# A change to a kernel

A Trainium2 kernel in raw Bass. Each change is traced through the code before it is run; then its result is given, and at the end why.

## The inputs

From the reference program:

~~~python
kernel_name = 'mk_adj_ffn_d2_adj_r2_8b69b6'
~~~

The reference program's inputs, by name, type and shape:

~~~text
x: float32 [32, 256, 128]
adj: float32 [256, 256]
L0_gnn_bias_in: float32 [256, 128]
L0_gnn_bias_out: float32 [256, 128]
L0_gnn_gate_w_in: float32 [128, 1]
L0_gnn_gate_b_in: float32 [256, 1]
L0_gnn_gate_w_out: float32 [128, 1]
L0_gnn_gate_b_out: float32 [256, 1]
L0_gnn_loop_gate: float32 [128, 1]
L0_ffn_U_i: float32 [128, 128]
L0_ffn_V_i: float32 [128, 128]
L0_ffn_b_i: float32 [128]
L0_ffn_U_f: float32 [128, 128]
L0_ffn_V_f: float32 [128, 128]
L0_ffn_b_f: float32 [128]
L0_ffn_U_c: float32 [128, 128]
L0_ffn_V_c: float32 [128, 128]
L0_ffn_b_c: float32 [128]
L0_ffn_U_o: float32 [128, 128]
L0_ffn_V_o: float32 [128, 128]
L0_ffn_b_o: float32 [128]
L1_gnn_W1: float32 [256, 128]
L1_gnn_b1: float32 [256]
L1_gnn_g1: float32 [256]
L1_gnn_be1: float32 [256]
L1_gnn_W2: float32 [128, 256]
L1_gnn_b2: float32 [128]
L1_gnn_g2: float32 [128]
L1_gnn_be2: float32 [128]
L1_ffn_Wg: float32 [128, 8]
L1_ffn_bg: float32 [8]
L1_ffn_W1: float32 [8, 128, 512]
L1_ffn_b1: float32 [8, 512]
L1_ffn_W2: float32 [8, 512, 128]
L1_ffn_b2: float32 [8, 128]
~~~

## The kernel

This version passes the check below. Parts that the changes do not touch are left out, as marked.

~~~python
from contextlib import ExitStack
import concourse.bass as bass
from concourse import mybir
F32 = mybir.dt.float32
BF16 = mybir.dt.bfloat16
F16 = mybir.dt.float16
I32 = mybir.dt.int32
U32 = mybir.dt.uint32
ALU = mybir.AluOpType
ACT = mybir.ActivationFunctionType
AX = mybir.AxisListType
B, N, D = 32, 256, 128
P = 128
C = N // P
TILES = C * B
Q = 4
GROUPS = TILES // Q
BANK = Q * P
H1 = 256
HC = H1 // P
E, F = 8, 512
J = F // P
GATES = 3
STEPS = BANK // B
BLOCKS = N // STEPS
EPS = 1e-5
RSQRT_MAGIC = float(0x5F3759DF)
NEWTON = 3
TOP = 2
# ... lines 30 to 35 stand in the diff
U = 3
ROUNDS = [n // U for n in SLOTS]
TABLE = max(SLOTS) + 2 * U - 1
AGG_1 = 0
CHAIN = 6 + 2 + 3 * NEWTON + 1
FINISH_1 = AGG_1 + 2 * B + 3
NORM_1 = FINISH_1 + CHAIN + 1
X2_2 = N // C + 2
# ... lines 44 to 58 left out
assert FIRST[SB] == TILES and all(n % U == 0 and n // U >= 4 for n in SLOTS)
def build(nc, x, adj, bias_in, bias_out, gate_w_in, gate_b_in, gate_w_out, gate_b_out, loop_gate,
          U_i, V_i, b_i, U_c, V_c, b_c, U_o, V_o, b_o, W1, b1, g1, be1, W2, b2, g2, be2,
# ... lines 62 to 65 left out
    with ctx:
# ... lines 67 to 70 left out
        rows = sb("rows", [P, TILES, D])
        nrm = sb("nrm", [P, TILES, D])
        cols = sb("cols", [P, TILES * P])
        hid = sb("hid", [P, HC * TILES * P])
# ... lines 75 to 81 left out
        w1e = of_hid(E * F)
        w2e = of_hid(E * F)
        b1e = of_hid(E * F)
        b2e = of_hid(E * D)
        h_pre = of_hid(U * F).rearrange("p (u f) -> p u f", u=U)
        h_T = of_hid(U * F).rearrange("p (u f) -> p u f", u=U)
        zeros = hid[:, (N + 1) * B:(N + 1) * B + SLOTS[0] * D]
        at = (N + 1) * B + SLOTS[0] * D
# ... lines 90 to 93 left out
        picked = [mem[:, a:a + TOP * n * D].rearrange("p (k g d) -> p k g d", k=TOP, g=n)
                  for mem, a, n in zip((cols, cols, nrm_flat, nrm_flat), (0, TOP * SIZES[0] * D, 0,
                                       TOP * SIZES[2] * D), SIZES)]
        x_slots, y_slots = ([nc.dram_tensor(f"{v}_slots{n}", (SLOTS[n] * P, D), F32, kind="Internal").ap()
                             for n in range(SB)] for v in "xy")
# ... lines 99 to 108 left out
        gates = sb("gates", [P, 4, TILES])
# ... lines 110 to 124 left out
        wg_sb = sb("wg_sb", [P, E])
        bg_sb = sb("bg_sb", [P, E])
        stats = sb("stats", [P, TILES, 6])
        bst = sb("bst", [P, HC + 1, GROUPS, 6])
        tmp = sb("tmp", [P, 4, TILES])
        rstd = sb("rstd", [P, TILES])
        nmr = sb("nmr", [P, TILES])
# ... lines 132 to 135 left out
        work = sb("work", [P, 2, Q, D])
# ... lines 137 to 141 left out
        logit = sb("logit", [P, TILES, E])
        m1 = sb("m1", [P, TILES])
        m2 = sb("m2", [P, TILES])
        pos = sb("pos", [P, E])
        x_in = sb("x_in", [P, U, D])
        x_T = sb("x_T", [P, U, D])
        y_out = sb("y_out", [P, U, D])
        before = sb("before", [P, P], BF16)
        all_ones = sb("all_ones", [P, P], BF16)
        mark = sb("mark", [P, TILES * E], BF16)
        ends = sb("ends", [P, 3, SB * E])
        iends = sb("iends", [P, SB * E], I32)
        slot = sb("slot", [P, TOP, TILES], U32)
        tile_no = sb("tile_no", [1, max(SLOTS)])
        expert = sb("expert", [1, SB, TABLE], I32)
# ... lines 157 to 162 stand in the diff
        ld_lstm = sem("ld_lstm")
        ld_bn = sem("ld_bn")
        ld_small = sem("ld_small")
        ld_moe = sem("ld_moe")
        zeros_set = sem("zeros_set")
        slots_zeroed = sem("slots_zeroed")
        marked = sem("marked")
        ranked = sem("ranked")
        slots_done = sem("slots_done")
        experts_known = sem("experts_known")
        scattered = [sem(f"scattered{n}") for n in range(SB)]
        x_loaded = [sem(f"x_loaded{n}") for n in range(U)]
# ... lines 175 to 182 left out
        y_stored = [sem(f"y_stored{n}") for n in range(U)]
        picked_done = [sem(f"picked{n}") for n in range(SB)]
# ... lines 185 to 187 left out
        consts = sem("consts")
        dch = sem("dch")
# ... lines 190 to 194 left out
        nrm_v = [sem(f"nrm_v{n}") for n in range(4)]
# ... lines 196 to 247 left out
        lg = sem("lg")
# ... lines 249 to 253 left out
        def _(sp):
# ... lines 255 to 274 left out
            sp.dma_start(b1e, mb1.rearrange("(a e) f -> a (e f)", a=1).to_broadcast([P, E * F])).then_inc(ld_moe, 16)
            sp.dma_start(b2e, mb2.rearrange("(a e) d -> a (e d)", a=1).to_broadcast([P, E * D])).then_inc(ld_moe, 16)
            def load(n, t, u):
                sp.dma_start(x_in[:, u, :], x_slots[n][bass.ds(t * P, P), :]).then_inc(x_loaded[u], 16)
            def store_rows(q):
                sp.wait_ge(mix_done, Q * (q + 1))
                c, b0 = q // 8, Q * (q % 8)
                sp.dma_start(out_v[:, c, b0:b0 + Q, :],
                             rows[:, Q * q:Q * q + Q, :]).then_inc(stored, 16)
            def first_loads(n):
                sp.wait_ge(scattered[n], 16 * TOP * SIZES[n])
                for t in range(U):
                    if n:
                        sp.wait_ge(x_turned, sum(SLOTS[:n]) - U + t + 1)
# ... lines 289 to 291 left out
            for n in range(SB):
                def step(i):
                    for u in range(U):
                        t = U * i + u
                        if not (isinstance(i, int) and i == ROUNDS[n] - 1):
                            sp.wait_ge(x_turned, base + t + 1)
                            load(n, t + U, u)
                        if not (isinstance(i, int) and t < 2):
                            sp.wait_ge(y_done, base + t - 1)
                            v = (u - 2) % U
                            sp.dma_start(y_slots[n][bass.ds((t - 2) * P, P), :],
                                         y_out[:, v, :]).then_inc(y_stored[v], 16)
                staged(sp, ROUNDS[n], step)
                if n + 1 < SB:
                    first_loads(n + 1)
                for t in (SLOTS[n] - 2, SLOTS[n] - 1):
                    sp.wait_ge(y_done, base + t + 1)
                    sp.dma_start(y_slots[n][t * P:(t + 1) * P, :],
                                 y_out[:, t % U, :]).then_inc(y_stored[t % U], 16)
                base += SLOTS[n]
# ... lines 312 to 315 left out
        def _(pool):
            nc.gpsimd.memset(ident[:, :], 0.0).then_inc(consts, 1)
            nc.gpsimd.memset(hs[:, 0, :], 0.0).then_inc(consts, 1)
            nc.gpsimd.memset(ones_bf[:, :], 1.0).then_inc(consts, 1)
            nc.gpsimd.memset(h_zero[:, :], 0.0).then_inc(consts, 1)
            nc.gpsimd.memset(cell[:, :], 0.0).then_inc(consts, 1)
            nc.gpsimd.iota(pos[:, :], [[-1, E]], base=E, channel_multiplier=0,
                           allow_small_or_imprecise_dtypes=True).then_inc(consts, 1)
            pool.wait_ge(consts, 1)
# ... lines 325 to 327 left out
            nc.gpsimd.memset(before[:, :], 0.0).then_inc(consts, 1)
            nc.gpsimd.memset(all_ones[:, :], 1.0).then_inc(consts, 1)
            nc.gpsimd.memset(expert[:, :, :], 0).then_inc(consts, 1)
            nc.gpsimd.iota(tile_no[:, :], [[1, max(SLOTS)]], base=0, channel_multiplier=0,
                           allow_small_or_imprecise_dtypes=True).then_inc(consts, 1)
            pool.wait_ge(consts, 8)
            nc.gpsimd.affine_select(out=before[:, :], in_=before[:, :], compare_op=ALU.is_ge, fill=1.0,
                                    base=0, pattern=[[-1, P]], channel_multiplier=1).then_inc(consts, 1)
            pool.wait_ge(gate_done, 1)
            pool.wait_ge(nrm_s[0], GROUPS // 2)
            pool.wait_ge(nrm_v[0], GROUPS // 2)
            steps_ = 0
            for b in range(0, B, 8):
                w, w2 = msg[:, b:b + 8, :], msg2[:, :, :]
                def gate(k):
                    return gates[:, k, B + b:B + b + 8].unsqueeze(2).to_broadcast([P, 8, D])
                def bias(v):
                    return v[:, 1, :].unsqueeze(1).to_broadcast([P, 8, D])
                for out_, a, g in ((w, bias(bout_sb), gate(1)), (w2, bias(bin_sb), gate(0)), (w, w, w2),
                                   (w2, nrm[:, B + b:B + b + 8, :], gate(2)), (w, w, w2)):
# ... lines 348 to 363 stand in the diff
                for u in range(U):
                    pool.wait_ge(y_stored[u], 16 * sum(ROUNDS[:n + 1]))
                for g in range(SIZES[n]):
                    for k in range(TOP):
                        nc.gpsimd.indirect_dma_start(
                            picked[n][:, k, g, :], None, y_slots[n],
                            bass.IndirectOffsetOnAxis(ap=slot[:, k, FIRST[n] + g:FIRST[n] + g + 1], axis=0)
                        ).then_inc(picked_done[n], 16)
        def cols_view(c, i, by_time):
            if not by_time:
                return cols[:, BANK * (i + 8 * c):BANK * (i + 8 * c + 1)]
            v = cols[:, :].rearrange("p (t b) -> p b t", b=B)
            return v[:, Q * i:Q * (i + 1), c * P:(c + 1) * P]
        def load_experts(eng, regs, n, i):
            eng.load(regs, expert[0:1, n, bass.ds(U * i, 2 * U - 1)])
            return [eng.snap(r, min_val=0, max_val=E - 1) for r in regs]
        @block.scalar
        def _(act):
            act.dma_start(a_rows[:, :, :], adj.rearrange("(c p) m -> p c m", p=P)).then_inc(ld_adj, 16)
            for k, w in enumerate((gate_w_in, gate_w_out, loop_gate)):
                act.dma_start(gw[:, k:k + 1], w).then_inc(ld_gnn, 16)
            for k, w in enumerate((gate_b_in, gate_b_out)):
                act.dma_start(gb[:, k, :], w.rearrange("(c p) a -> p (c a)", p=P),
# ... lines 387 to 396 left out
            for k, v in enumerate((b1, g1, be1)):
# ... lines 398 to 401 left out
            act.dma_start(wg_sb[:, :], Wg).then_inc(ld_small, 16)
            act.dma_start(bg_sb[:, :], bg.rearrange("(a n) -> a n", a=1).to_broadcast([P, E])).then_inc(ld_small, 16)
            def normalise(n, first=0, groups=GROUPS, copied=False, by_time=False):
                act.wait_ge(stat_done[n], 1)
                for q in range(first + 1, first + groups + 4 * copied, 2):
                    if q < first + groups:
                        for g in range(Q * q, Q * (q + 1)):
                            last = nc.scalar.activation(
                                (nrm_1 if n == 1 else nrm)[:, g, :], rows[:, g, :], ACT.Identity,
                                bias=nmr[:, g:g + 1], scale=rstd[:, g:g + 1])
                        last.then_inc(nrm_s[n], 1)
                    if copied and q >= 4:
                        act.wait_ge(tp[n], q - 3)
                        o, v = cols_view(0, q - 4, by_time), ps[:, 4 + (q - 4) % 4, :]
                        nc.scalar.copy(o, v.rearrange("p (b t) -> p b t", b=Q) if by_time else v
                                       ).then_inc(tp_s[n], 1)
            normalise(0, copied=True)
            act.wait_ge(gate_ps, 1)
            act.wait_ge(half_bias, 1)
            lgates = ps[:, 2, 0:3 * TILES].rearrange("p (g k) -> p k g", k=3)
# ... lines 422 to 428 left out
            for c in range(1):
                def scaled_bias(i):
                    for u in range(2):
                        if c or not isinstance(i, int):
                            act.wait_ge(s1_free, 8 * c + 2 * i + (u - 1))
                        for t in range(Q):
                            g = c * B + 2 * Q * i + (Q * u + t)
# ... lines 436 to 439 left out
            normalise(1, groups=GROUPS // 2, copied=True, by_time=True)
            def between(t):
                for start, base, ready, done in ((NORM_1, B, stat_done[4], fill_nrm),
                                                 (NORM_2, 0, stat_done[5], late_nrm)):
                    if start <= t < start + B // 2:
# ... lines 445 to 449 left out
                        last.then_inc(done, 1)
# ... lines 451 to 469 left out
            for q in range(-1, GROUPS):
                if q + 2 < GROUPS and q % 2:
                    act.wait_ge(ga, q + 3)
                    nc.scalar.copy(cols[:, BANK * (q + 2):BANK * (q + 3)], ps[:, 4 + (q + 2) % 4, :]).then_inc(ga_s, 1)
# ... lines 474 to 490 left out
            nc.scalar.activation(m2[:, :], m2[:, :], ACT.Exp).then_inc(lg_exp, 1)
# ... lines 492 to 496 left out
            def gelu_of(tg, v, first):
                act.wait_ge(turned, tg + 1)
                if not first:
# ... lines 500 to 502 left out
            for n in range(SB):
                copy_x(base, 0, n == 0)
                def step(i):
                    for u in range(U):
                        t = U * i + u
                        peel = isinstance(i, int)
                        if not (peel and t == SLOTS[n] - 1):
                            copy_x(base + t + 1, (u + 1) % U, peel and n == 0 and t < 2)
                        if not (peel and t == 0):
                            gelu_of(base + t - 1, (u - 1) % U, peel and n == 0 and t < 4)
                staged(act, ROUNDS[n], step)
                gelu_of(base + SLOTS[n] - 1, (SLOTS[n] - 1) % U, False)
                base += SLOTS[n]
        @block.vector
        def _(dve):
            chain = [0]
            def link(ins, times=1):
                chain[0] += times
                ins.then_inc(dch, 1)
                dve.wait_ge(dch, chain[0])
            def rsqrt_step(k, y, v, t):
# ... lines 524 to 526 left out
                if k == 1:
                    return nc.vector.tensor_scalar(y.bitcast(I32), t.bitcast(I32), -1.0, RSQRT_MAGIC,
                                                   ALU.mult, ALU.add)
                if k % 3 == 2:
                    return nc.vector.scalar_tensor_tensor(out=t, in0=y, scalar=-0.5, in1=y,
                                                          op0=ALU.mult, op1=ALU.mult)
                if k % 3 == 0:
                    return nc.vector.tensor_tensor(t, t, v, ALU.mult)
                return nc.vector.scalar_tensor_tensor(out=y, in0=t, scalar=1.5, in1=y,
                                                      op0=ALU.add, op1=ALU.mult)
# ... lines 537 to 539 left out
            def row_stats_step(k, g0, g1):
                me, qe = stats[:, g0:g1, 1], stats[:, g0:g1, 2]
                mo, qo = stats[:, g0:g1, 4], stats[:, g0:g1, 5]
                a, b, v, m = (tmp[:, n, g0:g1] for n in range(4))
                if k == 0:
                    return nc.vector.tensor_tensor(a, me, mo, ALU.subtract)
                if k == 1:
                    return nc.vector.tensor_tensor(b, qe, qo, ALU.add)
                if k == 2:
                    return nc.vector.tensor_tensor(a, a, a, ALU.mult)
                if k == 3:
                    return nc.vector.tensor_scalar(b, b, 1.0 / D, EPS, ALU.mult, ALU.add)
                if k == 4:
                    return nc.vector.scalar_tensor_tensor(out=v, in0=a, scalar=0.25, in1=b,
                                                          op0=ALU.mult, op1=ALU.add)
                if k == 5:
                    return nc.vector.tensor_tensor(m, me, mo, ALU.add)
                if k < CHAIN - 1:
                    return rsqrt_step(k - 6, rstd[:, g0:g1], v, a)
                return nc.vector.scalar_tensor_tensor(out=nmr[:, g0:g1], in0=m, scalar=-0.5,
                                                      in1=rstd[:, g0:g1], op0=ALU.mult, op1=ALU.mult)
            def row_stats(n, g0=0, g1=TILES):
                for k in range(CHAIN - 1):
# ... lines 563 to 569 stand in the diff
                            last = nc.vector.tensor_scalar(
                                (nrm_1 if n == 1 else nrm)[:, g, :], rows[:, g, :], rstd[:, g:g + 1],
                                nmr[:, g:g + 1], ALU.mult, ALU.add)
                        last.then_inc(nrm_v[n], 1)
                    if copied and q >= 4:
                        dve.wait_ge(tp[n], q - 3)
# ... lines 576 to 581 stand in the diff
                link(last)
            for n in range(8):
                dve.wait_ge(ld_x[n], 16)
                for g in range(8 * n, 8 * n + 8):
                    last = nc.vector.bn_stats(stats[:, g, :], rows[:, g, :])
            link(last)
            row_stats(0)
            dve.wait_ge(ld_gnn, 16 * 7)
            nc.vector.tensor_scalar(gbh[:, :, :], gb[:, :, :], 0.5, None, ALU.mult).then_inc(half_bias, 1)
            normalise(0, copied=True)
# ... lines 592 to 601 left out
            link(nc.vector.tensor_reduce(small[:, 0:2], s_rows[:, :, :], AX.X, ALU.add))
            link(nc.vector.tensor_reduce(small[:, 2:4], a_T[:, :, :], AX.X, ALU.add))
            for c in range(C):
                link(nc.vector.tensor_tensor(work[:, 0, c, :], a_rows[:, c, c * P:(c + 1) * P],
                                             ident[:, :], ALU.mult))
            link(nc.vector.tensor_reduce(small[:, 4:6], work[:, 0, 0:2, :], AX.X, ALU.add))
            link(nc.vector.tensor_tensor(small[:, 0:2], small[:, 0:2], small[:, 2:4], ALU.add))
            link(nc.vector.tensor_tensor(small[:, 0:2], small[:, 0:2], small[:, 4:6], ALU.subtract))
            rsqrt(small[:, 6:8], small[:, 0:2], small[:, 8:10])
            for c in range(C):
                last = nc.vector.tensor_scalar(s_rows[:, c, :], s_rows[:, c, :], small[:, 6 + c:7 + c],
                                               None, ALU.mult)
            last.then_inc(s_scaled, 1)
            dve.wait_ge(ld_lstm, 16 * 9)
            for k, half in enumerate((0.5, 1.0, 0.5)):
                nc.vector.tensor_scalar(Ux[:, k, :], Ux[:, k, :], half, None, ALU.mult)
                nc.vector.tensor_scalar(Vx[:, k, :], Vx[:, k, :], 0.5 * half, None, ALU.mult)
                last = nc.vector.tensor_scalar(bl[0:1, k * P:(k + 1) * P], bl[0:1, k * P:(k + 1) * P],
                                               half, None, ALU.mult)
            link(last)
            def split(parts, whole, rest):
                link(nc.vector.tensor_copy(parts[0], whole))
                link(nc.vector.tensor_tensor(rest, whole, parts[0], ALU.subtract))
                link(nc.vector.tensor_copy(parts[1], rest))
                link(nc.vector.tensor_tensor(rest, rest, parts[1], ALU.subtract))
# ... lines 627 to 632 left out
            for c in range(C):
                last = nc.vector.tensor_scalar(ah_T[:, c, :], ps[:, 3, c * N:(c + 1) * N],
                                               small[:, 6 + c:7 + c], None, ALU.mult)
            last.then_inc(prep_used, 1)
            dve.wait_ge(gate_th, 1)
            link(nc.vector.tensor_scalar(gates[:, 0:3, :], gates[:, 0:3, :], 0.5, 0.5, ALU.mult, ALU.add))
# ... lines 639 to 641 left out
            for c in range(1):
                def messages(i):
                    at = 8 * c + 2 * i
                    dve.wait_ge(s1_act, at + 2)
                    w = [work[:, t // Q, t % Q, :] for t in range(2 * Q)]
                    gs = [c * B + 2 * Q * i + t for t in range(2 * Q)]
# ... lines 648 to 677 left out
            dve.wait_ge(consts, 6)
            def between(t):
                j = (t - AGG_1 - 2) // 2
                even = (t - AGG_1) % 2 == 0
                if even and 0 <= j < B:
# ... lines 683 to 685 left out
                    nc.vector.scalar_tensor_tensor(out=msg[:, j, :], in0=ps[:, 6 + j % 2, 0:D],
                                                   scalar=gates[:, 3, B + j:B + j + 1], in1=msg[:, j, :],
                                                   op0=ALU.mult, op1=ALU.add).then_inc(fill_msg, 1)
# ... lines 689 to 698 left out
                for start, g0, done, links in ((FINISH_1, B, stat_done[4], 0),
                                               (FINISH_2, 0, stat_done[5], CHAIN)):
                    k = t - start
                    if 0 <= k < CHAIN:
                        dve.wait_ge(fill_chain, links + k + 1)
                        row_stats_step(k, g0, g0 + B).then_inc(done if k == CHAIN - 1 else fill_chain, 1)
# ... lines 705 to 722 left out
            def steps(i):
                for s in range(2 * STEPS):
                    t = 2 * STEPS * i + s
                    nc.vector.scalar_tensor_tensor(out=hc[:, :], in0=hs[:, bass.ds(t, 1), :].rearrange("p a b -> p (a b)"),
                                                   scalar=0.5, in1=cell[:, :], op0=ALU.mult,
                                                   op1=ALU.mult).then_inc(c_done, 1)
                    between(t)
                    dve.wait_ge(t_ig, t + 1)
                    nc.vector.scalar_tensor_tensor(out=ig[:, :], in0=T[:, 0, :], scalar=1.0, in1=T[:, 1, :],
                                                   op0=ALU.add, op1=ALU.mult).then_inc(c_done, 1)
# ... lines 733 to 736 left out
                    nc.vector.scalar_tensor_tensor(out=h_hi[:, :], in0=T[:, 2, :],
                                                   scalar=1.0, in1=tc[:, :], op0=ALU.add,
                                                   op1=ALU.mult).then_inc(hi_done, 1)
                    nc.vector.scalar_tensor_tensor(out=hs[:, t + 1, :], in0=T[:, 2, :],
                                                   scalar=1.0, in1=tc[:, :], op0=ALU.add,
                                                   op1=ALU.mult).then_inc(h_done, 1)
                    dve.wait_ge(h_done, t + 1)
                    nc.vector.tensor_tensor(h_lo[:, :], hs[:, t + 1, :], h_hi[:, :],
                                            ALU.subtract).then_inc(lo_done, 1)
            for i in range(BLOCKS // 2):
                steps(i)
            with dve.Fori(0, GROUPS // 8) as i:
                for u in range(4):
                    dve.wait_ge(tp[2], 4 * i + (u + 1))
                    v = rows[:, bass.ds(4 * Q * i + (B + Q * u), Q), :].rearrange("p a b -> p (a b)")
                    nc.vector.scalar_tensor_tensor(out=v, in0=ps[:, 4 + u, :], scalar=0.5, in1=v,
                                                   op0=ALU.mult, op1=ALU.add).then_inc(x2_done, 1)
            dve.wait_ge(x2_done, GROUPS // 2)
            tiles_stats(B, TILES)
            row_stats(2, B, TILES)
            normalise(2, first=GROUPS // 2, groups=GROUPS // 2)
            for q in range(-2, GROUPS):
                if q + 2 < GROUPS and q % 2 == 0:
                    dve.wait_ge(ga, q + 3)
                    nc.vector.tensor_copy(cols[:, BANK * (q + 2):BANK * (q + 3)],
                                          ps[:, 4 + (q + 2) % 4, :]).then_inc(ga_v, 1)
                for k in range(HC if q >= 0 else 0):
                    dve.wait_ge(hp_ev, HC * q + (k + 1))
                    last = nc.vector.bn_stats(bst[:, k, q, :], h1[:, k, BANK * q:BANK * (q + 1)])
            link(last)
            def bn_finish(ks, gamma, beta, done):
# ... lines 768 to 774 left out
                link(nc.vector.tensor_tensor(bsc[:, k0:k0 + n], small[:, 2:2 + n], gamma, ALU.mult))
                link(nc.vector.tensor_tensor(small[:, 0:n], mv[:, k0:k0 + n, 0], bsc[:, k0:k0 + n], ALU.mult))
                nc.vector.tensor_tensor(bsh[:, k0:k0 + n], beta, small[:, 0:n],
                                        ALU.subtract).then_inc(done, 1)
                dve.wait_ge(done, 1)
            dve.wait_ge(ld_small, 128)
            bn_finish([0, 1], bn1[:, 1, :], bn1[:, 2, :], bn1_done)
            with dve.Fori(0, GROUPS // 2) as i:
                for u in range(2):
                    dve.wait_ge(op, 2 * i + (u + 1))
                    v = cols[:, bass.ds(2 * BANK * i + BANK * u, BANK)]
# ... lines 786 to 790 left out
            with dve.Fori(0, GROUPS // 2) as i:
                v = cols[:, bass.ds(2 * BANK * i, BANK)]
                nc.vector.tensor_scalar(v, v, bsc[:, HC:HC + 1], bsh[:, HC:HC + 1],
                                        ALU.mult, ALU.add).then_inc(y_v, 1)
            with dve.Fori(0, GROUPS // 4) as i:
                for u in range(4):
                    dve.wait_ge(tp[4], 4 * i + (u + 1))
                    v = rows[:, :, :].rearrange("p (c b) d -> p b c d", c=C)[:, bass.ds(8 * i + 2 * u, 2), :, :]
                    s = ps[:, 4 + u, :].rearrange("p (b c d) -> p b c d", b=2, c=C)
                    nc.vector.tensor_tensor(v, v, s, ALU.add).then_inc(x3_done, 1)
# ... lines 801 to 890 stand in the diff
                dve.wait_ge(up_done, tg + 1)
                if not first:
                    dve.wait_ge(turned, tg - 2)
                nc.vector.tensor_tensor(h_pre[:, v, :], ps[:, v, :], b1e[:, bass.ds(e * F, F)],
                                        ALU.add).then_inc(biased, 1)
            def finish_rows(tg, rounds, v, e, first):
                dve.wait_ge(down_done, tg + 1)
                if not first:
# ... lines 899 to 901 left out
            def mix(n, g, m):
                for k in range(TOP):
                    for a in range(m):
                        at = bass.ds(FIRST[n] + a + g, 1)
                        r = rows[:, at, :].rearrange("p a d -> p (a d)")
                        nc.vector.scalar_tensor_tensor(
                            out=r, in0=picked[n][:, k, bass.ds(a + g, 1), :].rearrange("p a d -> p (a d)"),
                            scalar=weight[k][:, at], in1=r,
                            op0=ALU.mult, op1=ALU.add).then_inc((mix_step, mix_done)[k], 1)
                    if k == 0:
                        dve.wait_ge(mix_step, FIRST[n] + m + g)
            base = 0
            for n in range(SB):
                def step(i):
                    es = load_experts(dve, e_regs, n, i)
                    for u in range(U):
                        t = U * i + u
                        peel = isinstance(i, int)
                        add_bias(base + t, u, es[u + 2], peel and n == 0 and t < 3)
                        if not (peel and t < 2):
                            r = i + sum(ROUNDS[:n]) + (1 if u == 2 else 0) - 1
                            finish_rows(base + t - 2, r, (u - 2) % U, es[u], peel and n == 0 and t < 5)
                if n != 2:
                    staged(dve, ROUNDS[n], step)
                else:
                    step(0)
                    step(1)
                    dve.wait_ge(picked_done[0], 16 * TOP * SIZES[0])
                    with dve.Fori(2, 2 + SIZES[0]) as i:
                        step(i)
                        mix(0, i - 2, 1)
                    start = 2 + SIZES[0]
                    step(start)
                    start += 1
                    dve.wait_ge(picked_done[1], 16 * TOP * SIZES[1])
                    with dve.Fori(start, ROUNDS[n] - 1) as i:
                        step(i)
                        mix(1, 3 * i - 3 * start, 3)
                    step(ROUNDS[n] - 1)
                    mixed_tiles = 3 * (ROUNDS[n] - 1 - start)
                    mix(1, mixed_tiles, SIZES[1] - mixed_tiles)
                es = load_experts(dve, e_regs, n, ROUNDS[n])
                for t in (SLOTS[n] - 2, SLOTS[n] - 1):
                    finish_rows(base + t, sum(ROUNDS[:n + 1]) - 1, t % U, es[t - SLOTS[n] + 2], False)
                base += SLOTS[n]
            for n in (2, 3):
                dve.wait_ge(picked_done[n], 16 * TOP * SIZES[n])
                mix(n, 0, SIZES[n])
        @block.tensor
        def _(pe):
            def transposes(n, source, ready, groups=GROUPS, then=None):
                for q in range(groups + LAG * (then is not None)):
                    if q >= LAG and then is not None:
# ... lines 955 to 969 left out
            def normalised(n):
                def ready(q):
                    pe.wait_ge(nrm_v[n] if q % 2 == 0 else nrm_s[n], q // 2 + 1)
# ... lines 973 to 1020 left out
            pe.wait_ge(consts, 6)
# ... lines 1022 to 1050 left out
            def steps(i, last_round):
                for s in range(2 * STEPS):
# ... lines 1053 to 1072 left out
                    if piece < GATES * Q and not (last_round and s >= STEPS):
                        gate_inputs(2 * i + (s // STEPS + 1), 3 - bank0, piece // Q, piece % Q)
# ... lines 1075 to 1080 left out
            for q in range(GROUPS // 2):
                if q >= 4:
                    pe.wait_ge(x2_done, q - 3)
                for t in range(Q):
                    g = B + Q * q + t
# ... lines 1086 to 1090 left out
            pe.wait_ge(nrm_v[2], GROUPS // 4)
            pe.wait_ge(nrm_s[2], GROUPS // 4)
            for q in range(GROUPS + 2):
# ... lines 1094 to 1104 left out
                if h >= 0:
                    pe.wait_ge(ga_v if h % 2 == 0 else ga_s, h // 2 + 1)
                    for k in range(HC):
                        if h >= 2:
                            pe.wait_ge(hp_ev, HC * (h - 2) + k + 1)
                        nc.tensor.matmul(ps[:, 2 * (h % 2) + k, :], w_T[:, k, :],
                                         cols[:, BANK * h:BANK * (h + 1)], start=True, stop=True).then_inc(hp, 1)
            def output_layer(i):
                for u in range(2):
                    if not isinstance(i, int):
                        pe.wait_ge(op_ev, 2 * i + (u - 1))
                    for k in range(HC):
                        pe.wait_ge(relu_done, 4 * i + (2 * u + k + 1))
                        last = nc.tensor.matmul(ps[:, 2 + u, :], w_T[:, 2 + k, :],
                                                h1[:, k, bass.ds(2 * BANK * i + BANK * u, BANK)],
                                                start=(k == 0), stop=(k == HC - 1))
                    last.then_inc(op, 1)
            peeled(pe, GROUPS // 2, output_layer)
            for q in range(GROUPS):
                pe.wait_ge(y_v if q % 2 == 0 else y_s, q // 2 + 1)
                if q >= 4:
                    pe.wait_ge(x3_done, q - 3)
                for t in range(Q):
                    last = nc.tensor.transpose(ps[:, 4 + q % 4, t * P:(t + 1) * P],
# ... lines 1129 to 1145 stand in the diff
            def turn_x(tg, rounds, v, first):
                pe.wait_ge(x_loaded[v], 16 * rounds)
                if not first:
                    pe.wait_ge(x_copied, tg)
                nc.tensor.transpose(ps[:, 7, 0:P], x_in[:, v, :], ident[:, :]).then_inc(x_turned, 1)
            def up(tg, v, e, first):
                pe.wait_ge(x_copied, tg + 1)
                if not first:
# ... lines 1154 to 1156 left out
            def turn_h(tg, v, first):
                pe.wait_ge(biased, tg + 1)
                if not first:
                    pe.wait_ge(gelu_done, tg - 2)
                for j in range(J):
                    last = nc.tensor.transpose(ps[:, 3 + v, j * P:(j + 1) * P],
                                               h_pre[:, v, j * P:(j + 1) * P], ident[:, :])
                last.then_inc(turned, 1)
            def down(tg, v, e, first):
                pe.wait_ge(gelu_done, tg + 1)
                if not first:
# ... lines 1168 to 1174 left out
            for n in range(SB):
                done = sum(ROUNDS[:n])
                turn_x(base, done + 1, 0, n == 0)
                def step(i):
                    es = load_experts(pe, e_regs, n, i)
                    for u in range(U):
                        t = U * i + u
                        peel = isinstance(i, int)
                        if not (peel and t == SLOTS[n] - 1):
                            turn_x(base + t + 1, i + (done + 1 + (u == U - 1)), (u + 1) % U, False)
                        up(base + t, u, es[u + 2], peel and n == 0 and t < 3)
                        if not (peel and t < 1):
                            turn_h(base + t - 1, (u - 1) % U, peel and n == 0 and t < 4)
                        if not (peel and t < 2):
                            down(base + t - 2, (u - 2) % U, es[u], peel and n == 0 and t < 3)
                staged(pe, ROUNDS[n], step)
                es = load_experts(pe, e_regs, n, ROUNDS[n])
                turn_h(base + SLOTS[n] - 1, (SLOTS[n] - 1) % U, False)
                for t in (SLOTS[n] - 2, SLOTS[n] - 1):
                    down(base + t, t % U, es[t - SLOTS[n] + 2], False)
                base += SLOTS[n]
# ... lines 1196 to 1199 left out
_ARGS |= {k: "L1_gnn_" + k for k in ("W1", "b1", "g1", "be1", "W2", "b2", "g2", "be2")}
# ... lines 1201 to 1216 left out
~~~

## The check

Each version is built for the chip and then run in the instruction-level simulator with its race detector on. The run must end, and the outputs must be finite and agree with the reference within bounds. A version can fail by a data race, a semaphore race, a deadlock, NaN or inf, wrong values, a read of memory that it has not written, or a refusal by the build. The simulator fills memory that was never written with NaN and refuses most reads of bytes that still belong to an earlier tile.

## Change 1, to the kernel above

~~~diff
--- before.py
+++ after.py
@@ -30,6 +30,9 @@
 LAG = 4
 SIZES = (7, 25, 25, 7)
 SB = len(SIZES)
+ROUTE_1, ROUTE_2 = 12, 16
+RANK_1 = 9
+LG_AFTER = ((SIZES[0] - 1) // Q, GROUPS // 2 - 1, GROUPS - 1)
 FIRST = [sum(SIZES[:n]) for n in range(SB + 1)]
 SLOTS = [TOP * n + E - 1 for n in SIZES]
 ZERO_DMAS = sum(-(-n // SLOTS[0]) for n in SLOTS)
@@ -157,6 +160,7 @@
         ps = ctx.enter_context(nc.psum_tensor("ps", [P, 8, BANK], F32))
         mk = [h_T[:, k, :].rearrange("p (g e) -> p g e", e=E) for k in range(3)]
         run = [h_pre[:, 0, :], h_pre[:, 1, :]]
+        run_table = h_pre[:, 2, :].rearrange("p (t e) -> p t e", e=E)
         ld_x = [sem(f"ld_x{n}") for n in range(8)]
         ld_adj = sem("ld_adj")
         ld_gnn = sem("ld_gnn")
@@ -348,16 +352,17 @@
                     nc.gpsimd.tensor_tensor(out_, a, g, ALU.add if a is w else ALU.mult).then_inc(msg_step, 1)
                     steps_ += 1
                     pool.wait_ge(msg_step, steps_)
-            pool.wait_ge(slots_done, TOP)
             pool.wait_ge(slots_zeroed, 16 * ZERO_DMAS)
             pool.wait_ge(nrm_s[3], GROUPS // 2)
+            pool.wait_ge(nrm_v[3], GROUPS // 2)
             for n in range(SB):
+                pool.wait_ge(slots_done, TOP * min(n + 1, 2))
                 for g in range(FIRST[n], FIRST[n + 1]):
                     for k in range(TOP):
                         nc.gpsimd.indirect_dma_start(
                             x_slots[n], bass.IndirectOffsetOnAxis(ap=slot[:, k, g:g + 1], axis=0),
                             nrm[:, g, :], None).then_inc(scattered[n], 16)
-            pool.wait_ge(lg, 1)
+            pool.wait_ge(lg, len(LG_AFTER))
             for n in range(SB):
                 pool.wait_ge(scattered[n], 16 * TOP * SIZES[n])
             for n in range(SB):
@@ -563,7 +568,7 @@
                     link(row_stats_step(k, g0, g1))
                 row_stats_step(CHAIN - 1, g0, g1).then_inc(stat_done[n], 1)
                 dve.wait_ge(stat_done[n], 1)
-            def normalise(n, first=0, groups=GROUPS, copied=False, by_time=False):
+            def normalise(n, first=0, groups=GROUPS, copied=False, by_time=False, beside=None):
                 for q in range(first, first + groups + 4 * copied, 2):
                     if q < first + groups:
                         for g in range(Q * q, Q * (q + 1)):
@@ -576,6 +581,8 @@
                         o, v = cols_view(0, q - 4, by_time), ps[:, 4 + (q - 4) % 4, :]
                         nc.vector.tensor_copy(o, v.rearrange("p (b t) -> p b t", b=Q) if by_time else v
                                               ).then_inc(tp_v[n], 1)
+                    if beside is not None:
+                        beside(q)
             def tiles_stats(g0=0, g1=TILES):
                 for g in range(g0, g1):
                     last = nc.vector.bn_stats(stats[:, g, :], rows[:, g, :])
@@ -801,90 +808,116 @@
             dve.wait_ge(x3_done, GROUPS)
             tiles_stats()
             row_stats(3)
-            normalise(3, copied=True)
-            dve.wait_ge(lg, 1)
-            lps = ps[:, 0, :].rearrange("p (g e) -> p g e", e=E)
-            def over(v):
-                return v.unsqueeze(2).to_broadcast([P, TILES, E])
-            def each(v):
-                return v.unsqueeze(1).to_broadcast([P, TILES, E])
-            def first_of(mask, m, scratch):
-                link(nc.vector.tensor_tensor(scratch, logit[:, :, :], over(m), ALU.is_equal))
-                link(nc.vector.tensor_tensor(scratch, scratch, each(pos[:, :]), ALU.mult))
-                link(nc.vector.tensor_reduce(tmp[:, 0, :], scratch, AX.X, ALU.max))
-                link(nc.vector.tensor_tensor(mask, scratch, over(tmp[:, 0, :]), ALU.is_equal))
-            link(nc.vector.tensor_tensor(logit[:, :, :], lps, each(bg_sb[:, :]), ALU.add))
-            link(nc.vector.tensor_reduce(m1[:, :], logit[:, :, :], AX.X, ALU.max))
-            first_of(mk[0], m1[:, :], mk[2])
-            link(nc.vector.scalar_tensor_tensor(out=logit[:, :, :], in0=mk[0], scalar=-1e30,
-                                                in1=logit[:, :, :], op0=ALU.mult, op1=ALU.add))
-            link(nc.vector.tensor_reduce(m2[:, :], logit[:, :, :], AX.X, ALU.max))
-            first_of(mk[1], m2[:, :], mk[2])
+            def pick_experts(g0, g1):
+                n = g1 - g0
+                lps = ps[:, 0, :].rearrange("p (g e) -> p g e", e=E)[:, g0:g1, :]
+                lo = logit[:, g0:g1, :]
+                first, second, scratch = (v[:, g0:g1, :] for v in mk)
+                def over(v):
+                    return v.unsqueeze(2).to_broadcast([P, n, E])
+                def each(v):
+                    return v.unsqueeze(1).to_broadcast([P, n, E])
+                def first_of(mask, m):
+                    link(nc.vector.tensor_tensor(scratch, lo, over(m), ALU.is_equal))
+                    link(nc.vector.tensor_tensor(scratch, scratch, each(pos[:, :]), ALU.mult))
+                    link(nc.vector.tensor_reduce(tmp[:, 0, g0:g1], scratch, AX.X, ALU.max))
+                    link(nc.vector.tensor_tensor(mask, scratch, over(tmp[:, 0, g0:g1]), ALU.is_equal))
+                link(nc.vector.tensor_tensor(lo, lps, each(bg_sb[:, :]), ALU.add))
+                link(nc.vector.tensor_reduce(m1[:, g0:g1], lo, AX.X, ALU.max))
+                first_of(first, m1[:, g0:g1])
+                link(nc.vector.scalar_tensor_tensor(out=lo, in0=first, scalar=-1e30, in1=lo,
+                                                    op0=ALU.mult, op1=ALU.add))
+                link(nc.vector.tensor_reduce(m2[:, g0:g1], lo, AX.X, ALU.max))
+                first_of(second, m2[:, g0:g1])
+            def mark_experts(g0, g1):
+                first, second = (v[:, g0:g1, :].rearrange("p g e -> p (g e)") for v in mk[0:2])
+                nc.vector.tensor_tensor(mark[:, g0 * E:g1 * E], first, second, ALU.add).then_inc(marked, 1)
+            def place(n0, n1, done):
+                g0, g1 = FIRST[n0], FIRST[n1]
+                tiles, blocks = g1 - g0, n1 - n0
+                rank, tot = (v[:, g0:g1, :].rearrange("p g e -> p (g e)") for v in (mk[2], logit))
+                rs = [v[:, 0:tiles * E] for v in run]
+                dve.wait_ge(ranked, done)
+                nc.vector.tensor_copy(rank, ps[:, 1, g0 * E:g1 * E])
+                link(nc.vector.tensor_copy(tot, ps[:, 2, g0 * E:g1 * E]))
+                link(nc.vector.tensor_copy(rs[0], tot))
+                src, dst, step = 0, 1, 1
+                while step < tiles:
+                    nc.vector.tensor_copy(rs[dst][:, 0:step * E], rs[src][:, 0:step * E])
+                    link(nc.vector.tensor_tensor(rs[dst][:, step * E:], rs[src][:, step * E:],
+                                                 rs[src][:, :(tiles - step) * E], ALU.add))
+                    src, dst, step = dst, src, 2 * step
+                upto = [rs[src][:, (FIRST[n + 1] - g0 - 1) * E:(FIRST[n + 1] - g0) * E] for n in range(n0, n1)]
+                w = blocks * E
+                count, sum_a, sum_b = (ends[:, k, 0:w] for k in range(3))
+                last = nc.vector.tensor_copy(ends[:, 0, 0:E], upto[0])
+                for n in range(1, blocks):
+                    last = nc.vector.tensor_tensor(ends[:, 0, n * E:(n + 1) * E], upto[n], upto[n - 1],
+                                                   ALU.subtract)
+                link(last)
+                link(nc.vector.tensor_scalar(iends[:, 0:w], count, float(P - 1), None, ALU.add))
+                link(nc.vector.tensor_scalar(iends[:, 0:w], iends[:, 0:w], 7, None, ALU.arith_shift_right))
+                nc.vector.tensor_copy(count, iends[:, 0:w])
+                link(nc.vector.tensor_copy(sum_a, iends[:, 0:w]))
+                a, b, step = sum_a, sum_b, 1
+                while step < E:
+                    va, vb = (v.rearrange("p (s e) -> p s e", s=blocks) for v in (a, b))
+                    nc.vector.tensor_copy(vb[:, :, 0:step], va[:, :, 0:step])
+                    link(nc.vector.tensor_tensor(vb[:, :, step:], va[:, :, step:], va[:, :, :E - step], ALU.add))
+                    a, b, step = b, a, 2 * step
+                end = a
+                link(nc.vector.tensor_tensor(count, end, count, ALU.subtract))
+                link(nc.vector.tensor_scalar(count, count, float(P), None, ALU.mult))
+                if blocks > 1:
+                    for n in range(1, blocks):
+                        v = ends[:, 0, n * E:(n + 1) * E]
+                        last = nc.vector.tensor_tensor(v, v, upto[n - 1], ALU.subtract)
+                    link(last)
+                link(nc.vector.tensor_tensor(rank, rank, rs[src], ALU.add))
+                link(nc.vector.tensor_tensor(rank, rank, tot, ALU.subtract))
+                for n in range(n0, n1):
+                    v = mk[2][:, FIRST[n]:FIRST[n + 1], :]
+                    first = ends[:, 0, (n - n0) * E:(n - n0 + 1) * E]
+                    last = nc.vector.tensor_tensor(
+                        v, v, first.unsqueeze(1).to_broadcast([P, SIZES[n], E]), ALU.add)
+                link(last)
+                for k in range(TOP):
+                    link(nc.vector.tensor_tensor(mk[k][:, g0:g1, :], mk[k][:, g0:g1, :],
+                                                 mk[2][:, g0:g1, :], ALU.mult))
+                    link(nc.vector.tensor_reduce(tmp[:, 3, g0:g1], mk[k][:, g0:g1, :], AX.X, ALU.add))
+                    nc.vector.tensor_copy(slot[:, k, g0:g1], tmp[:, 3, g0:g1]).then_inc(slots_done, 1)
+                    dve.wait_ge(slots_done, TOP * (done - 1) + k + 1)
+                for n in range(n0, n1):
+                    ts = SLOTS[n]
+                    v = run_table[0:1, 0:ts, :]
+                    link(nc.vector.tensor_tensor(
+                        v, tile_no[:, 0:ts].unsqueeze(2).to_broadcast([1, ts, E]),
+                        end[0:1, (n - n0) * E:(n - n0 + 1) * E].unsqueeze(1).to_broadcast([1, ts, E]),
+                        ALU.is_ge))
+                    link(nc.vector.tensor_reduce(tmp[0:1, 3, 0:ts], v, AX.X, ALU.add))
+                    nc.vector.tensor_scalar(expert[0:1, n, U - 1:U - 1 + ts], tmp[0:1, 3, 0:ts],
+                                            float(E - 1), None, ALU.min).then_inc(experts_known, 1)
+                    dve.wait_ge(experts_known, n + 1)
+            def route_early(q):
+                if q == ROUTE_1:
+                    dve.wait_ge(lg, 1)
+                    pick_experts(0, FIRST[1])
+                    mark_experts(0, FIRST[1])
+                if q == ROUTE_2:
+                    place(0, 1, 1)
+                    dve.wait_ge(lg, 2)
+                    pick_experts(FIRST[1], TILES // 2)
+            normalise(3, copied=True, beside=route_early)
+            dve.wait_ge(lg, 3)
+            pick_experts(TILES // 2, TILES)
+            mark_experts(FIRST[1], TILES)
             nc.vector.tensor_tensor(m2[:, :], m2[:, :], m1[:, :], ALU.subtract).then_inc(lg_dif, 1)
+            place(1, SB, 2)
             dve.wait_ge(lg_exp, 1)
             link(nc.vector.tensor_scalar(tmp[:, 0, :], m2[:, :], 1.0, None, ALU.add))
             link(nc.vector.reciprocal(tmp[:, 1, :], tmp[:, 0, :]))
             link(nc.vector.tensor_tensor(tmp[:, 2, :], tmp[:, 1, :], m2[:, :], ALU.mult))
             weight = [tmp[:, 1, :], tmp[:, 2, :]]
-            flat = [v[:, :, :].rearrange("p g e -> p (g e)") for v in mk]
-            nc.vector.tensor_tensor(mark[:, :], flat[0], flat[1], ALU.add).then_inc(marked, 1)
-            dve.wait_ge(ranked, 1)
-            tot = logit[:, :, :].rearrange("p g e -> p (g e)")
-            rank = flat[2]
-            link(nc.vector.tensor_copy(rank, ps[:, 1, :]))
-            link(nc.vector.tensor_copy(tot, ps[:, 2, :]))
-            link(nc.vector.tensor_copy(run[0], tot))
-            src, dst, step = 0, 1, 1
-            while step < TILES:
-                nc.vector.tensor_copy(run[dst][:, 0:step * E], run[src][:, 0:step * E])
-                link(nc.vector.tensor_tensor(run[dst][:, step * E:], run[src][:, step * E:],
-                                             run[src][:, :(TILES - step) * E], ALU.add))
-                src, dst, step = dst, src, 2 * step
-            upto = [run[src][:, (FIRST[n + 1] - 1) * E:FIRST[n + 1] * E] for n in range(SB)]
-            link(nc.vector.tensor_copy(ends[:, 0, 0:E], upto[0]))
-            for n in range(1, SB):
-                last = nc.vector.tensor_tensor(ends[:, 0, n * E:(n + 1) * E], upto[n], upto[n - 1],
-                                               ALU.subtract)
-            link(last)
-            link(nc.vector.tensor_scalar(iends[:, :], ends[:, 0, :], float(P - 1), None, ALU.add))
-            link(nc.vector.tensor_scalar(iends[:, :], iends[:, :], 7, None, ALU.arith_shift_right))
-            link(nc.vector.tensor_copy(ends[:, 0, :], iends[:, :]))
-            link(nc.vector.tensor_copy(ends[:, 1, :], ends[:, 0, :]))
-            at_, to, step = 1, 2, 1
-            while step < E:
-                a = ends[:, at_, :].rearrange("p (s e) -> p s e", s=SB)
-                b = ends[:, to, :].rearrange("p (s e) -> p s e", s=SB)
-                nc.vector.tensor_copy(b[:, :, 0:step], a[:, :, 0:step])
-                link(nc.vector.tensor_tensor(b[:, :, step:], a[:, :, step:], a[:, :, :E - step], ALU.add))
-                at_, to, step = to, at_, 2 * step
-            end = ends[:, at_, :]
-            link(nc.vector.tensor_tensor(ends[:, 0, :], end, ends[:, 0, :], ALU.subtract))
-            link(nc.vector.tensor_scalar(ends[:, 0, :], ends[:, 0, :], float(P), None, ALU.mult))
-            for n in range(1, SB):
-                v = ends[:, 0, n * E:(n + 1) * E]
-                last = nc.vector.tensor_tensor(v, v, upto[n - 1], ALU.subtract)
-            link(last)
-            link(nc.vector.tensor_tensor(rank, rank, run[src], ALU.add))
-            link(nc.vector.tensor_tensor(rank, rank, tot, ALU.subtract))
-            for n in range(SB):
-                v = mk[2][:, FIRST[n]:FIRST[n + 1], :]
-                last = nc.vector.tensor_tensor(
-                    v, v, ends[:, 0, n * E:(n + 1) * E].unsqueeze(1).to_broadcast([P, SIZES[n], E]), ALU.add)
-            link(last)
-            for k in range(TOP):
-                link(nc.vector.tensor_tensor(mk[k][:, :, :], mk[k][:, :, :], mk[2][:, :, :], ALU.mult))
-                link(nc.vector.tensor_reduce(m1[:, :], mk[k][:, :, :], AX.X, ALU.add))
-                nc.vector.tensor_copy(slot[:, k, :], m1[:, :]).then_inc(slots_done, 1)
-            for n in range(SB):
-                ts = SLOTS[n]
-                v = logit[0:1, 0:ts, :]
-                link(nc.vector.tensor_tensor(
-                    v, tile_no[:, 0:ts].unsqueeze(2).to_broadcast([1, ts, E]),
-                    end[0:1, n * E:(n + 1) * E].unsqueeze(1).to_broadcast([1, ts, E]), ALU.is_ge))
-                link(nc.vector.tensor_reduce(m2[0:1, 0:ts], v, AX.X, ALU.add))
-                nc.vector.tensor_scalar(expert[0:1, n, U - 1:U - 1 + ts], m2[0:1, 0:ts],
-                                        float(E - 1), None, ALU.min).then_inc(experts_known, 1)
-            dve.wait_ge(experts_known, SB)
             dve.wait_ge(ld_moe, 16 * (2 * E + 2))
             e_regs = [dve.alloc_register(f"dve_e{n}") for n in range(2 * U - 1)]
             def add_bias(tg, v, e, first):
@@ -1129,17 +1162,23 @@
                                                cols[:, (Q * q + t) * P:(Q * q + t + 1) * P], ident[:, :])
                 last.then_inc(tp[4], 1)
             pe.wait_ge(ld_small, 128)
+            def rank_marks(g0, g1, n):
+                pe.wait_ge(marked, n)
+                nc.tensor.matmul(ps[:, 1, g0 * E:g1 * E], before[:, :], mark[:, g0 * E:g1 * E],
+                                 start=True, stop=True)
+                nc.tensor.matmul(ps[:, 2, g0 * E:g1 * E], all_ones[:, :], mark[:, g0 * E:g1 * E],
+                                 start=True, stop=True).then_inc(ranked, 1)
+            pe.wait_ge(consts, 11)
             def router_logits(q):
                 for g in range(Q * q, Q * q + Q):
                     last = nc.tensor.matmul(ps[:, 0, E * g:E * g + E], cols[:, g * P:(g + 1) * P], wg_sb[:, :],
                                             start=True, stop=True)
-                if q == GROUPS - 1:
+                if q in LG_AFTER:
                     last.then_inc(lg, 1)
+                if q == RANK_1:
+                    rank_marks(0, FIRST[1], 1)
             transposes(3, lambda q, t: nrm[:, Q * q + t, :], normalised(3), then=router_logits)
-            pe.wait_ge(marked, 1)
-            pe.wait_ge(consts, 11)
-            nc.tensor.matmul(ps[:, 1, :], before[:, :], mark[:, :], start=True, stop=True)
-            nc.tensor.matmul(ps[:, 2, :], all_ones[:, :], mark[:, :], start=True, stop=True).then_inc(ranked, 1)
+            rank_marks(FIRST[1], TILES, 2)
             pe.wait_ge(ld_moe, 16 * (2 * E + 2))
             pe.wait_ge(experts_known, SB)
             e_regs = [pe.alloc_register(f"pe_e{n}") for n in range(2 * U - 1)]
~~~

### Trace

1. The hunks in order.
   - Constants: `ROUTE_1, ROUTE_2 = 12, 16`, `RANK_1 = 9`, `LG_AFTER = (1, 7, 15)`.
   - `run_table` is a view of `h_pre[:, 2, :]`.
   - Pool: `slots_done` is waited per block, `nrm_v[3]` is added, and `lg` is waited at 3.
   - DVE `normalise` gains a `beside` callback.
   - Routing is split into `pick_experts`, `mark_experts` and `place`, which touch PSUM banks 0, 1, 2, `logit`, `mk`, `run`, `ends`, `tmp`, `slot` and `expert`.
   - PE: `rank_marks` is split in two, `lg` is incremented three times, and the `consts` wait moves earlier.

2. Constants. `FIRST = [0, 7, 32, 57, 64]` and `SLOTS = [21, 57, 57, 21]`. Logit group 1 ends at tile 7, covering block 0's tiles 0 to 6. Group 7 ends at tile 31, covering `TILES // 2`. Group 15 ends at tile 63. Every count fits its pick.

3. `run_table`. `h_pre` has three rows of 512 words; `run` takes rows 0 and 1, and row 2 holds 64 x 8. The six `of_hid` requests sum to 4096 * 3 + 1024 + 1536 * 2 = 16384, exactly `hid`. If they are cut in order, `h_pre` starts at 13312 and `h_T` at 14848, while `zeros` ends at 10912. The `hid` users of the BN phase finished before `x3_done`, which DVE has waited for. The first write of the table is the `is_ge`, before its reduce. No overlap appears.

4. Pool waits. For n = 0 the wait is `slots_done >= 2`; for n >= 1 it is 4. `place(0,1,1)` raises it to 1 and 2, and `place(1,SB,2)` to 3 and 4. The first scatter reads `slot` columns 0 to 6 while later writes go to 7 to 63. `nrm_s[3] >= 8` and `nrm_v[3] >= 8` cover all `nrm` tiles. The gathers overwrite `cols` and `nrm` only after `lg >= 3` and all `scattered` counts, so the last router matmul has read `cols`.

5. Could the earlier rank request deadlock? DVE's loop is q = 0, 2, ..., 18.
   - At q = 0 it normalises group 0 and the callback does nothing.
   - At q = 12 it normalises group 12, waits `tp[3] >= 9`, copies group 8, then waits `lg >= 1`, from PE's group 1 logits at trip 5. It then raises `marked` to 1.
   - PE at trip 13 runs `router_logits(9)` and waits `marked >= 1`. It needs ACT's copy of group 9, made at ACT q = 13 after `tp >= 10`. Nothing there depends on PE's later trips.
   - DVE at q = 16 needs `tp >= 13`, which PE gave at trip 12, then `ranked >= 1` and `lg >= 2`, both reachable.
   - At q = 18 it needs `tp >= 15`, given by trip 14, and group 14's input was normalised at q = 14. The order is acyclic.

6. Semaphore values. `lg` comes from PE alone, in matmul order, to 1, 2, 3. `marked` and `slots_done` come from DVE alone, `ranked` from PE alone. `experts_known` reaches 1 in the first place and 2 to 4 in the second, matching `n + 1`. No wait can be met by a foreign increment.

7. The split prefix sums. For 7 tiles the steps are 1, 2, 4, with a last add of (7 - 4) * 8 = 24 columns; three swaps leave the result in `rs[1]`. For 57 tiles the steps are 1 to 32, six swaps, result in `rs[0]`. `upto` for blocks 1 to 3 ends at local tiles 24, 49 and 56, which is right. With three blocks `w` = 24 columns. The expert prefix takes three swaps, so `end` is `sum_b`, leaving `count` intact. Subtracting `upto[n - 1]` uses local block indices, and block 1 correctly subtracts nothing.

8. Are `mk`, `logit` or `m2` lost between the parts? All writes to them in `pick_experts` and `place` stay within `g0:g1`. `place(0,1,1)` touches columns 0 to 6 only. `m2 - m1` increments `lg_dif` and ACT's Exp rewrites `m2`; the new `place` uses `tmp[:, 3]` instead of `m1` and `m2`, so it does not meet the Exp. The weights in `tmp` rows 1 and 2 are written later. `mark` columns 56 to 511 are written before the second rank matmul.

9. Constants on PE. The `consts >= 11` wait now precedes all logits, hence both rank matmuls. DVE reads `tile_no` and rewrites `expert` after `ranked`, which inherits that wait. Banks 1 and 2: the second rank matmul waits `marked >= 2`, which DVE issues after `place(0,1,1)` has copied both banks. The `start=True` matmuls accumulate nothing, so cleared bits do no harm.

10. Bank 0 is now the question. PE writes `ps[:, 0, E * g:E * g + E]` for all 16 groups. DVE's `pick_experts` reads `lps = ps[:, 0, :]...[:, g0:g1, :]` in its first add. Formerly that read came after the single `lg` increment at group 15, so PE was finished with the bank. Is it still so?
    - At DVE q = 12, `lg >= 1` proves only groups 0 and 1. DVE has just copied group 8, so PE may enter `router_logits(8)`, writing bytes 1024 to 1151 of bank 0, then group 9. PE's first stop for DVE is `marked >= 1`, after those groups' matmuls.
    - DVE meanwhile reads bytes 0 to 223 of the same bank on all 128 partitions. No wait holds PE away from it.

11. The same at q = 16. DVE copies group 12, waits `ranked >= 1` and `lg >= 2`, and reads columns 56 to 255. PE after rank 1 may run groups 10, 11 and onward; groups 12 and 13 can proceed once copied. The only later DVE gate is the copy of group 14, at q = 18. So writes of columns 320 upward are unordered with this read too. The third pick waits `lg >= 3` and is clean.

12. Do disjoint columns save it? The Trainium skill's PSUM page says that TensorE writing and VectorE reading the same bank and 32-partition quadrant at once raises a collision even at disjoint columns, and that guarding must be by bank and quadrant, not address. Both accesses span all four quadrants. The bytes are disjoint, so a detector comparing only bytes would stay silent; the check names a bank conflict among data races.

13. Weighing. Indices, counters, buffers and the wait order all close. The remaining fault is bank 0: nothing orders DVE's early reads of logits with PE's writes of later groups, first at `pick_experts(0, FIRST[1])`, again at `pick_experts(FIRST[1], TILES // 2)`. The forecast is a PSUM bank conflict, with doubt only over whether the detector works per bank.

Verdict before the run: it fails with a data race (chance of passing: 35 in 100).

### Result

The version failed with a data race.

~~~text
PsumBankConflict: PSUM bank conflict (core 0): DVE READ(ps) and the earlier PE WRITE(ps) both use PSUM bank 0, partitions 0-31, and nothing orders them: the earlier instruction is PE instruction #5591 and engine DVE is only synchronized with PE instructions through #5579.
Prior Instruction I-16681 :  PE Matmult out=[dt.float32@ps_set+216:[[4096, 128], [1, 8]]] in=[dt.float32@wg_sb_set:[[8, 128], [1, 8]], dt.float32@cols_set+3456:[[8192, 128], [1, 128]]] start_tensor_calc=True stop_tensor_calc=True tile_size=(128, 128) tile_position=(0, 0) 
Current Instruction I-8177 : DVE TensorTensor wait:S[lg]>=1 out=[dt.float32@logit_set:[[512, 128], [1, 56]]] in=[dt.float32@ps_set:[[4096, 128], [1, 56]], dt.float32@bg_sb_set:[[8, 128], [0, 7], [1, 8]]] op=AluOpType.add  update:S[dch]++1
~~~

## Trying a fix

Step 10 found it, with steps 11 and 12. The reader is the first add of `pick_experts(0, FIRST[1])`, 56 columns after `lg` >= 1. The PE write at `ps` column 216 is tile 27, group 6. The repair must separate the three picks' tiles by bank.

~~~diff
--- before.py
+++ after.py
@@ -35,4 +35,5 @@
 LG_AFTER = ((SIZES[0] - 1) // Q, GROUPS // 2 - 1, GROUPS - 1)
 FIRST = [sum(SIZES[:n]) for n in range(SB + 1)]
+LOGIT_BANK = [1] * FIRST[1] + [0] * (TILES // 2 - FIRST[1]) + [3] * (TILES // 2)
 SLOTS = [TOP * n + E - 1 for n in SIZES]
 ZERO_DMAS = sum(-(-n // SLOTS[0]) for n in SLOTS)
@@ -811,5 +812,5 @@
             def pick_experts(g0, g1):
                 n = g1 - g0
-                lps = ps[:, 0, :].rearrange("p (g e) -> p g e", e=E)[:, g0:g1, :]
+                lps = ps[:, LOGIT_BANK[g0], :].rearrange("p (g e) -> p g e", e=E)[:, g0:g1, :]
                 lo = logit[:, g0:g1, :]
                 first, second, scratch = (v[:, g0:g1, :] for v in mk)
@@ -1172,5 +1173,5 @@
             def router_logits(q):
                 for g in range(Q * q, Q * q + Q):
-                    last = nc.tensor.matmul(ps[:, 0, E * g:E * g + E], cols[:, g * P:(g + 1) * P], wg_sb[:, :],
+                    last = nc.tensor.matmul(ps[:, LOGIT_BANK[g], E * g:E * g + E], cols[:, g * P:(g + 1) * P], wg_sb[:, :],
                                             start=True, stop=True)
                 if q in LG_AFTER:
~~~

Tiles 0 to 6 use bank 1, tiles 7 to 31 bank 0, the rest bank 3, so each early read leaves PE writing elsewhere. `rank_marks` reuses bank 1 only after `marked`, behind the linked first pick. The transposes of `transposes(3, ...)` keep banks 4 to 7, and bank 3's output-layer results were consumed before `x3_done`. No wait is added, so no deadlock. The risk is a left-out user of bank 1 or 3, or a second fault hidden so far. Chance of passing: 85 in 100.

The patched version passed the check.

The run confirms that three logit banks satisfy the check; it was not run on a chip. The patch cures the fault, adds no wait and keeps the early routing. "The repair must separate the three picks' tiles by bank" is too strong: a wait holding PE back would also order them, at the cost of overlap. The forecast's claim that bank 3's "output-layer results were consumed before `x3_done`" rests partly on left-out lines.

## Why change 1 failed

The deciding rule, in the message and the Trainium skill's PSUM page, is ordering by bank and quadrant. The page gives `PSUM_COLLISION` and mostly wrong read data for a TensorE write overlapping a VectorE read, disjoint columns included, so on a chip the logits read by DVE can be wrong (not run). Before the change, DVE read the bank after the single `lg` increment at `GROUPS - 1`.

The trace in hindsight. The forecast was right, and steps 10 and 12 decided it. The result settles the doubt in steps 12 and 13, since the detector works per bank. It names a write of group 6, where step 10 took groups 8 and 9 as the example. The arithmetic in steps 2, 3, 7 and 10 recounts correctly. Step 11's "writes of columns 320 upward are unordered with this read too" goes too far: by the gate that the step itself names, group 14's logits wait for DVE's copy at q = 18, which follows the read, so only the writes of columns 320 to 447 (groups 10 to 13) are unordered with it. Another clause is false: step 12 ends with "the check names a bank conflict among data races", but the printed check lists a data race and names no bank conflict. Only the result shows that a bank conflict is counted as a data race.

Step 3 rested on left-out `of_hid` lines and said so with "If they are cut in order". Step 11's second conflict, at `pick_experts(FIRST[1], TILES // 2)`, was not reported. The patched version does not have it, since that pick reads bank 0, complete at `lg >= 2`, while the later logits go to bank 3.

To carry over. When a consumer of matmul results is moved ahead of the producer's last write, check which later writes still go to the same PSUM bank and quadrants, because a semaphore that covers only the columns read does not order them.
